# Finer spreading of the PE side work (sum transposes, concept scores and sums, output products, searches) over the key-tile steps of the attention loop, with the matching ACT and DVE waits and the tail

A Trainium2 kernel in raw Bass, reviewed for correctness before it was run.

## The reference

~~~python
import numpy as np
import jax
import jax.numpy as jnp
def _softmax(x, axis=-1):
    return jax.nn.softmax(x, axis=axis)
def _gelu(x):
    return jax.nn.gelu(x, approximate=True)
def _silu(x):
    return jax.nn.silu(x)
def _sigmoid(x):
    return jax.nn.sigmoid(x)
def _layernorm(x, axis=-1, eps=1e-5):
    m = jnp.mean(x, axis=axis, keepdims=True)
    v = jnp.var(x, axis=axis, keepdims=True)
    return (x - m) / jnp.sqrt(v + eps)
def _scatter_add(tgt, idx, src, axis=0):
    return tgt.at[idx].add(src)
def _segment_sum(src, seg, n):
    return jax.ops.segment_sum(src, seg, n)
kernel_name = 'mk_conv_seq_d1_conv_nchw512_4b6f95'
def setup_inputs(seed: int = 0):
    np.random.seed(seed)
    _w = jnp.asarray
    def _rec_inputs():
        import jax
        import jax.numpy as jnp
        _gk = jax.random.key(seed)
        x = -0.0003929 + 0.9999 * jax.random.normal(jax.random.fold_in(_gk, 1), (8, 512, 64, 64), jnp.float32)
        return x
    x = _rec_inputs()
    def _L0_conv_setup():
        import jax, jax.numpy as jnp
        import numpy as np
        LATENT_CH = 64
        def conv1x1(x, w):
            gain = 1.0 / np.sqrt(w.shape[1])
            return jnp.einsum('bchw,oc->bohw', x, w * gain)
        def casual_attention(q, k, v):
            score = jnp.einsum('bcn,bcm->bnm', q, k)
            score = jax.nn.softmax(score, axis=-1)
            return jnp.einsum('bnm,bcm->bnc', score, v)
        key = jax.random.key(seed)
        ks = jax.random.split(key, 8)
        B, C, H, W = (8, 512, 64, 64)
        L, P = (LATENT_CH, 256)
        return {'feature_map': jax.random.normal(ks[0], (B, C, H, W), jnp.float32), 'concepts': jax.random.normal(ks[1], (P, L), jnp.float32), 'w_theta': jax.random.normal(ks[2], (L, C), jnp.float32), 'w_phi': jax.random.normal(ks[3], (L, C), jnp.float32), 'w_g': jax.random.normal(ks[4], (L, C), jnp.float32), 'w_o': jax.random.normal(ks[5], (C, L), jnp.float32), 'gamma_sa': jnp.float32(0.1), 'gamma_moca': jnp.float32(0.1)}
    _L0_conv_all = _L0_conv_setup()
    _L0_conv_in = {k: v for k, v in _L0_conv_all.items() if k in ('concepts', 'w_theta', 'w_phi', 'w_g', 'w_o', 'gamma_sa', 'gamma_moca', )}
    del _L0_conv_all
    return {
        "x": x,
        "L0_conv_concepts": _L0_conv_in["concepts"],
        "L0_conv_w_theta": _L0_conv_in["w_theta"],
        "L0_conv_w_phi": _L0_conv_in["w_phi"],
        "L0_conv_w_g": _L0_conv_in["w_g"],
        "L0_conv_w_o": _L0_conv_in["w_o"],
        "L0_conv_gamma_sa": _L0_conv_in["gamma_sa"],
        "L0_conv_gamma_moca": _L0_conv_in["gamma_moca"],
    }
def reference(x, L0_conv_concepts, L0_conv_w_theta, L0_conv_w_phi, L0_conv_w_g, L0_conv_w_o, L0_conv_gamma_sa, L0_conv_gamma_moca):
    import jax
    import jax.numpy as jnp
    def _L0_conv_ref(feature_map, concepts, w_theta, w_phi, w_g, w_o, gamma_sa, gamma_moca):
        import jax, jax.numpy as jnp
        import numpy as np
        LATENT_CH = 64
        def conv1x1(x, w):
            gain = 1.0 / np.sqrt(w.shape[1])
            return jnp.einsum('bchw,oc->bohw', x, w * gain)
        def casual_attention(q, k, v):
            score = jnp.einsum('bcn,bcm->bnm', q, k)
            score = jax.nn.softmax(score, axis=-1)
            return jnp.einsum('bnm,bcm->bnc', score, v)
        B, C, H, W = feature_map.shape
        L = LATENT_CH
        HW = H * W
        th = conv1x1(feature_map, w_theta).reshape(B, L, HW)
        ph = conv1x1(feature_map, w_phi).reshape(B, L, HW)
        g = conv1x1(feature_map, w_g).reshape(B, L, HW)
        lat = casual_attention(th, ph, g).reshape(B, L, H, W)
        sa_out = gamma_sa * conv1x1(lat, w_o) + feature_map
        enc = conv1x1(sa_out, w_theta).reshape(B, L, HW)
        phi_c = concepts.T[None]
        phi_c = jnp.broadcast_to(phi_c, (B, L, concepts.shape[0]))
        lat2 = casual_attention(enc, phi_c, phi_c).reshape(B, L, H, W)
        out = gamma_moca * conv1x1(lat2, w_o) + sa_out
        return out
    def _gn(v, G=32, eps=1e-5):
        B_, C_, H_, W_ = v.shape
        g = v.reshape(B_, G, C_ // G, H_, W_)
        m = jnp.mean(g, axis=(2, 3, 4), keepdims=True)
        s = jnp.var(g, axis=(2, 3, 4), keepdims=True)
        return ((g - m) / jnp.sqrt(s + eps)).reshape(v.shape)
    def _ln_c(v, eps=1e-6):
        m = jnp.mean(v, axis=1, keepdims=True)
        s = jnp.var(v, axis=1, keepdims=True)
        return (v - m) / jnp.sqrt(s + eps)
    def _ln_t(v, eps=1e-5):
        m = jnp.mean(v, axis=-1, keepdims=True)
        s = jnp.var(v, axis=-1, keepdims=True)
        return (v - m) / jnp.sqrt(s + eps)
    def _to_tokens(v):
        B_, C_, H_, W_ = v.shape
        return v.reshape(B_, C_, H_ * W_).transpose(0, 2, 1)
    def _from_tokens(t, like):
        B_, C_, H_, W_ = like.shape
        return t.transpose(0, 2, 1).reshape(B_, C_, H_, W_)
    x = _L0_conv_ref(x, L0_conv_concepts, L0_conv_w_theta, L0_conv_w_phi, L0_conv_w_g, L0_conv_w_o, L0_conv_gamma_sa, L0_conv_gamma_moca)
    return x
_drawn_inputs = setup_inputs
def setup_inputs(seed=0):
    import zlib
    import numpy as np
    out = dict(_drawn_inputs(seed))
    spreads = {}
    factors = {}
    for name, (base, spread) in spreads.items():
        noise = np.random.default_rng([zlib.crc32(name.encode()), seed]).standard_normal(out[name].shape)
        drawn = base * np.exp(spread * noise) if base else spread * noise
        out[name] = jnp.asarray(drawn.astype(out[name].dtype))
    for name, factor in factors.items():
        out[name] = (out[name] * factor).astype(out[name].dtype)
    return out
~~~

## The kernel before

This version passed the check below.

Parts that the change does not touch are left out, as marked.

~~~python
import math
import concourse.bass as bass
from concourse import mybir
from contextlib import ExitStack
BATCH, CH, LATENT, CONCEPTS = 8, 512, 64, 256
PIXELS = 64 * 64
PART = 128
BLOCK = 512
BLOCKS = PIXELS // BLOCK
SUBS = BLOCK // PART
KTILES = CH // PART
KEYTILES = PIXELS // PART
CTILES = CONCEPTS // PART
XSLOTS = 2
NE = 4
NL = 2
XPOOL = 2
PAIRS = BLOCKS // 2
LEAD = 3
SEARCHES = BLOCKS * SUBS
SHIFT_STEP = 26
SEARCHED = [min(SEARCHES, -(-(t + 1) * SEARCHES // 25)) for t in range(KEYTILES)]
SETUP_STEPS = 6
FIRST = 1
SEARCH_BANKS = 4
# ... lines 26 to 34 left out
def attention_kernel(nc, x, w_thetaphi, w_g, w_o_t, w_o, concepts_t, concepts, gamma_sa, gamma_moca, consts, out):
    fp32 = mybir.dt.float32
    fp32r = mybir.dt.float32r
    ALU = mybir.AluOpType
    ACT = mybir.ActivationFunctionType
    AX = mybir.AxisListType
# ... lines 41 to 43 left out
    lat_dram = nc.dram_tensor("lat_scratch", (BATCH, PIXELS * LATENT), fp32).ap()
    clat_dram = nc.dram_tensor("clat_scratch", (BATCH, PIXELS * LATENT), fp32).ap()
# ... lines 46 to 50 left out
    with ctx:
        def sb(name, shape, dt=fp32):
            return ctx.enter_context(nc.sbuf_tensor(name, shape, dt))
        def bank(name, shape=(PART, 512)):
            return ctx.enter_context(nc.psum_tensor(name, list(shape), fp32))
        def sem(name):
            return ctx.enter_context(nc.semaphore(name))
# ... lines 58 to 321 left out
        def _(pool):
# ... lines 323 to 337 left out
            def lat_step(n1, lane=lanes[0]):
                pool.wait_ge(lat_high, n1 + 1)
                nc.gpsimd.tensor_tensor(lane.lat_split[64:128, :], lane.lat_in[64:128, :],
                                        raw(lane.lat_split[64:128, :]), ALU.subtract).then_inc(lat_low, 1)
            def mix_step(n2, had, lane=lanes[0]):
                pool.wait_ge(lane.mix_loaded, 64 * (had + 1))
                nc.gpsimd.tensor_tensor(lane.mix_in[:, 0, :], lane.mix_in[:, 0, :], lane.mix_in[:, 1, :], ALU.add)\
                    .then_inc(mix_added, 1)
            def mix_low_step(n2, lane=lanes[0]):
                pool.wait_ge(mix_high, n2 + 1)
                nc.gpsimd.tensor_tensor(lane.mix_split[64:128, :], lane.mix_in[64:128, 0, :],
                                        raw(lane.mix_split[64:128, :]), ALU.subtract).then_inc(mix_low, 1)
            def attend(b, j, parity, side, first=False, last=False):
                n = b * BLOCKS + j
                for t in range(KEYTILES):
                    split_probs(b, j, t)
                    if side >= 1 and t == POOL_CONCEPT:
                        pool.wait_ge(probs_low_ready, n * KEYTILES + t + 1)
                        lat_step(n - BLOCKS)
                        pool.wait_ge(lat_low, n - BLOCKS + 1 + FIRST)
                    if side >= 2 and t == POOL_OUTPUT["mix"]:
                        mix_step(n - 2 * BLOCKS, n - 2 * BLOCKS)
                    if side >= 2 and t == POOL_OUTPUT["low"]:
                        pool.wait_ge(probs_low_ready, n * KEYTILES + t + 1)
                        mix_low_step(n - 2 * BLOCKS)
                        pool.wait_ge(mix_low, n - 2 * BLOCKS + 1 + FIRST)
            def tail(pair, concept):
                blocks = list(tail_blocks(pair, concept))
                pool.wait_ge(mix_low, blocks[0][3] + FIRST)
                if concept:
                    for lane, j, n1, n2, had1, had2 in blocks:
# ... lines 369 to 373 left out
                for lane, j, n1, n2, had1, had2 in blocks:
                    mix_low_step(n2, lane)
                    pool.wait_ge(mix_low, n2 + 1 + FIRST)
            split_x(0, 0)
            schedule(pool.Fori, project, attend, lambda b: None, tail)
        @block.scalar
        def _(act):
            def split_x(kb, slot):
                act.wait_ge(x_loaded[slot], 16 * (kb // XSLOTS + 1))
                nc.scalar.activation(x_high[:, slot, :, :], x_in[:, slot, :, :], ACT.Copy).then_inc(x_high_ready, 1)
            def copy_values(b, j):
                kb = b * BLOCKS + j
                act.wait_ge(g_turned, kb + 1)
                nc.scalar.activation(values[:, tiles_of(j), 0:LATENT], g_by_key, ACT.Copy)\
                    .then_inc(values_high_ready, 1)
            def project(b, j, parity):
                kb = b * BLOCKS + j
                if not (isinstance(j, int) and j == 0):
# ... lines 392 to 394 left out
                tp = score_bank[parity]
                act.wait_ge(thetaphi_ready, kb + 1)
                nc.scalar.activation(keys_high[0:64, block_cols(j)], tp[64:128, :], ACT.Copy)
                nc.scalar.activation(keys_high[64:128, block_cols(j)], tp[64:128, :], ACT.Copy)
                nc.scalar.activation(queries_flat[0:64, q_cols(b, j)], tp[0:64, :], ACT.Copy)
                nc.scalar.activation(queries_shift[0:64, block_cols(j)], tp[0:64, :], ACT.Copy)\
                    .then_inc(high_ready, 1)
                act.wait_ge(g_ready, kb + 1)
                if not (isinstance(kb, int) and kb == 0):
                    act.wait_ge(g_turned, kb)
                nc.scalar.activation(g_parts[:, :], side_bank[0][:, :], ACT.Copy).then_inc(g_copied, 1)
                if splits_ahead(b, j):
                    act.wait_ge(x_loaded[parity], x_count(b, j + XSLOTS))
                    nc.scalar.activation(x_high[:, parity, :, :], x_in[:, parity, :, :], ACT.Copy)\
                        .then_inc(x_high_ready, 1)
            def copy_sums(b, j):
                kb = b * BLOCKS + j
                act.wait_ge(probs_used, (kb + 1) * KEYTILES)
                act.wait_ge(sums_turned, kb + FIRST)
                nc.scalar.activation(sums_t[:, :], sum_bank[:, :], ACT.Copy).then_inc(sums_copied, 1)
            def copy_shift(b, j):
                act.wait_ge(shift_ready, b * BLOCKS + j + 1)
                nc.scalar.activation(queries_shift[64:65, block_cols(j)], max_bank[0][0:1, :], ACT.Copy)\
                    .then_inc(shift_taken, 1)
            def exp_scores(b, j, t):
                n = (b * BLOCKS + j) * KEYTILES + t
                started = not (isinstance(n, int) and n < NE)
                act.wait_ge(scores_ready, n + 1)
                if started:
                    act.wait_ge(probs_low_ready, n - NE + 1)
                    act.wait_ge(probs_added, n - NE + 1)
                nc.scalar.activation(probs[:, t % NE, :], score_bank[t % 2][:, :], ACT.Exp).then_inc(probs_ready, 1)
                if started:
                    act.wait_ge(probs_used, n - NE + 1)
                nc.scalar.activation(probs_high[:, t % NE, :], score_bank[t % 2][:, :], ACT.Exp)\
                    .then_inc(probs_high_ready, 1)
            def concept_step(step, n1, had, lane=lanes[0], banks=side_bank):
                if step == "lat":
                    act.wait_ge(lane.lat_loaded, 32 * (had + 1))
                    nc.scalar.activation(lane.lat_split[:, :], lane.lat_in[:, :], ACT.Copy).then_inc(lat_high, 1)
                if step == "enc":
                    act.wait_ge(enc_ready, n1 + 1)
                    nc.scalar.activation(lane.cqueries[0:64, :], banks[0][0:64, :], ACT.Copy)
                    nc.scalar.activation(lane.cqueries_shift[0:64, :], banks[0][0:64, :], ACT.Copy)\
                        .then_inc(enc_high, 1)
                if step == "shift":
                    act.wait_ge(cshift_ready, n1 + 1)
                    nc.scalar.activation(lane.cqueries_shift[64:65, :], banks[0][0:1, :], ACT.Copy)\
                        .then_inc(cshift_taken, 1)
                if step == "probs":
                    for t in range(CTILES):
                        act.wait_ge(cscores_ready, CTILES * n1 + t + 1)
                        nc.scalar.activation(lane.cprobs[:, t, :], banks[1 - t][:, :], ACT.Exp)\
                            .then_inc(cprobs_ready, 1)
                if step == "sums":
                    act.wait_ge(csums_ready, n1 + 1)
                    nc.scalar.activation(lane.csums_t[:, :], banks[1][0:LATENT + 1, :], ACT.Copy)\
                        .then_inc(csums_copied, 1)
            def output_step(n2, lane=lanes[0]):
                act.wait_ge(mix_added, n2 + 1)
                nc.scalar.activation(lane.mix_split[:, :], lane.mix_in[:, 0, :], ACT.Copy).then_inc(mix_high, 1)
            def attend(b, j, parity, side, first=False, last=False):
                n = b * BLOCKS + j
                if first:
                    copy_values(b, BLOCKS - 1)
                    copy_shift(b, 0)
                for t in range(KEYTILES):
                    if t == LEAD - 1 and not first:
# ... lines 463 to 470 left out
            def tail(pair, concept):
# ... lines 472 to 475 left out
                if concept:
                    act.wait_ge(enc_ready, blocks[0][2])
                    concept_steps("lat")
                    concept_steps("enc")
                act.wait_ge(resid_ready, KTILES * blocks[0][3])
                for lane, j, n1, n2, had1, had2 in blocks:
                    output_step(n2, lane)
# ... lines 483 to 489 left out
        def _(dve):
            steps = [0]
            def then(ins):
                steps[0] += 1
                ins.then_inc(setup_dve, 1)
                dve.wait_ge(setup_dve, steps[0])
            def split_x(kb, slot):
                dve.wait_ge(x_high_ready, kb + 1)
                nc.vector.tensor_tensor(x_low[:, XPOOL:KTILES, :], x_in[:, slot, XPOOL:KTILES, :],
                                        raw(x_high[:, slot, XPOOL:KTILES, :]), ALU.subtract).then_inc(x_low_dve, 1)
            gain = float(1.0 / math.sqrt(CH))
            out_gain = float(1.0 / math.sqrt(LATENT))
# ... lines 502 to 504 left out
            for i, buffer in enumerate(released):
                nc.vector.memset(tile_max[:, i // BLOCKS, i % BLOCKS:i % BLOCKS + 1], 0.0).then_inc(buffer, FIRST)
            nc.vector.memset(tile_max[:, SUBS - 1, :], 0.0).then_inc(max_taken, SEARCH_BANKS)
            nc.vector.memset(raw(keys_low[64:128, :]), 0.0)
            nc.vector.memset(raw(queries_shift[64:128, :]), 0.0)
# ... lines 510 to 515 left out
            split_x(0, 0)
            dve.wait_ge(consts_in, 16)
            nc.vector.tensor_scalar(neg_ident[:, :], ident[:, :], -1.0, None, ALU.mult)
            for half in (0, 64):
                for folded in (fold, fold_r):
                    nc.vector.tensor_copy(folded[half:half + 64, :], ident[half:half + 64, half:half + 64])
            dve.wait_ge(weights_in, 16 * 10)
            nc.vector.tensor_scalar(raw_tp[:, :, :], raw_tp[:, :, :], gain, None, ALU.mult)
            nc.vector.tensor_scalar(raw_g[:, :, :], raw_g[:, :, :], gain, None, ALU.mult)
# ... lines 525 to 537 left out
            assert steps[0] == SETUP_STEPS
            dve.wait_ge(setup_pe, 1)
            product = side_bank[0][0:64, 0:LATENT]
            nc.vector.tensor_copy(w_to_high[0:64, :], product)
# ... lines 542 to 545 left out
            def take_max(entry, out, searched):
                dve.wait_ge(max_ready, entry + 1)
                nc.vector.reduce_max(out, searched[:, :], AX.X).then_inc(max_taken, 1)
            def finish_max(kb):
                dve.wait_ge(max_taken, (kb + 1) * SEARCHES + SEARCH_BANKS)
                nc.vector.tensor_reduce(row_max[:, :], tile_max[:, :, :], AX.X, ALU.max).then_inc(row_max_ready, 1)
            def first_search(b, j):
                for s in range(SUBS):
                    at = slice(j, j + 1) if isinstance(j, int) else ds(j, 1)
                    take_max(b * BLOCKS * SEARCHES + j * SUBS + s, tile_max[:, s, at], first_search_bank[s])
            def low_values(b, j):
                kb = b * BLOCKS + j
                dve.wait_ge(values_high_ready, kb + 1)
                nc.vector.tensor_tensor(values[:, tiles_of(j), LATENT:PART], g_by_key,
                                        raw(values[:, tiles_of(j), 0:LATENT]), ALU.subtract)\
                    .then_inc(values_ready, 1)
            def project(b, j, parity):
                kb = b * BLOCKS + j
                tp = score_bank[parity]
# ... lines 565 to 567 left out
                elif not (isinstance(b, int) and b == 0):
                    normalize(b - 1, BLOCKS - 1)
                dve.wait_ge(high_ready, kb + 1)
                nc.vector.tensor_tensor(queries_flat[64:128, q_cols(b, j)], tp[0:64, :],
                                        raw(queries_flat[0:64, q_cols(b, j)]), ALU.subtract)
                nc.vector.tensor_tensor(keys_low[0:64, block_cols(j)], tp[64:128, :],
                                        raw(keys_high[64:128, block_cols(j)]), ALU.subtract).then_inc(low_ready, 1)
                if has_next(b, j):
                    dve.wait_ge(g_ready, kb + 1)
                    split_x(kb + 1, 1 - parity)
            def add_probs(b, j, t):
                kb = b * BLOCKS + j
                n = kb * KEYTILES + t
                if t == 0:
                    return
                dve.wait_ge(probs_ready, n + 1)
                if t == 1:
                    if not (isinstance(kb, int) and kb == 0):
                        dve.wait_ge(probs_added, kb * KEYTILES)
                    nc.vector.tensor_tensor(total_bank[:, :], probs[:, 0, :], probs[:, 1, :], ALU.add)\
                        .then_inc(probs_added, 2)
                    return
                dve.wait_ge(probs_added, n)
                if t == KEYTILES - 1:
                    dve.wait_ge(sums_turned, kb + FIRST)
                nc.vector.tensor_tensor(total[:, :] if t == KEYTILES - 1 else total_bank[:, :], total_bank[:, :],
                                        probs[:, t % NE, :], ALU.add).then_inc(probs_added, 1)
            def normalize(b, j):
                kb = b * BLOCKS + j
                turned = side_bank[1][:, 0:SUBS * (LATENT + 1)].rearrange("p (s c) -> p s c", s=SUBS)
                dve.wait_ge(sums_turned, kb + 1 + FIRST)
                nc.vector.reciprocal(inv[:, :], turned[:, :, LATENT]).then_inc(inv_ready, 1)
                dve.wait_ge(inv_ready, kb + 1)
                dve.wait_ge(lat_stored, 16 * kb + FIRST)
                nc.vector.tensor_tensor(lat_out[:, :, :], turned[:, :, 0:LATENT],
                                        inv[:, :].unsqueeze(2).to_broadcast([PART, SUBS, LATENT]), ALU.mult)\
                    .then_inc(lat_ready, 1)
            def concept_step(step, n1, had, lane=lanes[0], banks=side_bank):
                if step == "enc":
                    dve.wait_ge(enc_high, n1 + 1)
                    nc.vector.tensor_tensor(lane.cqueries[64:128, :], banks[0][0:64, :],
                                            raw(lane.cqueries[0:64, :]), ALU.subtract).then_inc(enc_low, 1)
                if step == "max":
                    for i in range(2):
                        dve.wait_ge(cmax_ready, 2 * n1 + i + 1)
                        nc.vector.tensor_reduce(lane.crow_max[:, 2 * i:2 * i + 2],
                                                banks[i][:, :].rearrange("p (s m) -> p s m", s=2),
                                                AX.X, ALU.max).then_inc(crow_max_ready, 1)
                if step == "normalize":
                    turned = banks[0][:, 0:SUBS * (LATENT + 1)].rearrange("p (s c) -> p s c", s=SUBS)
                    dve.wait_ge(csums_turned, n1 + 1)
                    nc.vector.reciprocal(lane.cinv[:, :], turned[:, :, LATENT]).then_inc(cinv_ready, 1)
                    dve.wait_ge(cinv_ready, n1 + 1)
                    dve.wait_ge(lane.clat_stored, 16 * had + FIRST)
                    nc.vector.tensor_tensor(lane.clat_out[:, :, :], turned[:, :, 0:LATENT],
                                            lane.cinv[:, :].unsqueeze(2).to_broadcast([PART, SUBS, LATENT]),
                                            ALU.mult).then_inc(clat_ready, 1)
            def output_step(step, n2, had, lane=lanes[0], banks=side_bank):
                for k in (step, step + 1):
                    if k == 0:
                        dve.wait_ge(lane.resid_loaded, 16 * (had + 1))
                    dve.wait_ge(resid_ready, KTILES * n2 + k + 1)
                    nc.vector.tensor_tensor(lane.resid[:, k, :], lane.resid[:, k, :], banks[1 - k % 2][:, :],
                                            ALU.add).then_inc(resid_added, 1)
            def attend(b, j, parity, side, first=False, last=False):
                n = b * BLOCKS + j
                if first:
                    first_search(b, BLOCKS - 1)
                    finish_max(n)
                    low_values(b, BLOCKS - 1)
                done = 0
                for t in range(KEYTILES):
                    add_probs(b, j, t)
                    if not last:
                        for i in range(done, SEARCHED[t]):
                            take_max((n + 1) * SEARCHES + i, tile_max[:, i % SUBS, i // SUBS:i // SUBS + 1],
                                     max_bank[i % 2])
                        if done < SEARCHES == SEARCHED[t]:
                            finish_max(n + 1)
                        done = SEARCHED[t]
                    if t == TURN_STEP and not first:
                        normalize(b, j - 1)
                    if side >= 1 and t in DVE_CONCEPT:
                        concept_step(DVE_CONCEPT[t], n - BLOCKS, n - BLOCKS)
                    if side >= 2 and t in DVE_OUTPUT:
                        output_step(DVE_OUTPUT[t], n - 2 * BLOCKS, n - 2 * BLOCKS)
            def tail(pair, concept):
                blocks = list(tail_blocks(pair, concept))
                def concept_steps(step):
                    for i, (lane, j, n1, n2, had1, had2) in enumerate(blocks):
                        concept_step(step, n1, had1, lane, tail_banks[i])
                if concept:
                    concept_steps("enc")
                    concept_steps("max")
                for i, (lane, j, n1, n2, had1, had2) in enumerate(blocks):
                    for step in (0, 2):
                        output_step(step, n2, had2, lane, tail_out_banks[i])
                if concept:
                    concept_steps("normalize")
            def finish(b):
                normalize(b, BLOCKS - 1)
                if is_last(b):
                    nc.vector.memset(raw(lanes[1].cqueries_shift[64:128, :]), 0.0)
            schedule(dve.Fori, project, attend, finish, tail)
        @block.tensor
        def _(pe):
            mm = nc.tensor.matmul
            pe.wait_ge(setup_dve, SETUP_STEPS)
            for k in range(KTILES):
                last = mm(side_bank[0][0:64, 0:LATENT], raw_o[:, k, :], raw_tp[:, k, 0:LATENT],
                          start=k == 0, stop=k == KTILES - 1)
            last.then_inc(setup_pe, 1)
            pe.wait_ge(setup_ready, 1)
            def first_search(b, j, s):
# ... lines 682 to 684 left out
                mm(first_search_bank[s][:, :], search_q[:, 0, s * PART:(s + 1) * PART], keys_high[:, block_cols(j)],
                   start=True, stop=True).then_inc(max_ready, 1)
            def search(kb, parity, i):
                entry = kb * SEARCHES + i
                pe.wait_ge(max_taken, entry - 1 + SEARCH_BANKS)
# ... lines 690 to 692 left out
            def shift_row(kb):
                pe.wait_ge(row_max_ready, kb + 1)
                for s in range(SUBS):
                    last = mm(max_bank[0][0:1, s * PART:(s + 1) * PART], row_max[:, s:s + 1], neg_ident[:, :],
                              start=True, stop=True)
                last.then_inc(shift_ready, 1)
            def turn_g(b, j):
                kb = b * BLOCKS + j
                pe.wait_ge(g_copied, kb + 1)
                pe.wait_ge(values_ready, kb + FIRST)
                for s in range(SUBS):
                    last = mm(side_bank[1][:, s * LATENT:(s + 1) * LATENT], g_parts[:, s * PART:(s + 1) * PART],
                              fold[:, :], start=True, stop=True)
                last.then_inc(g_turned, 1)
            def project(b, j, parity):
                kb = b * BLOCKS + j
                first = isinstance(j, int) and j == 0
                tp, g = score_bank[parity], side_bank[0]
                high = x_high[:, parity, :, :]
                def product(out, weights, part, start=False, stop=False):
                    for k in range(KTILES):
                        last = mm(out[:, :], weights[:, k, :], part[:, k, :],
# ... lines 715 to 722 left out
                if first:
                    pe.wait_ge(lat_ready, b * BLOCKS + FIRST)
                    if not isinstance(b, int) or b > 1:
                        pe.wait_ge(clat_ready, (b - 1) * BLOCKS + FIRST)
# ... lines 727 to 736 left out
                pe.wait_ge(x_low_dve, kb + 1)
                product(tp, w_tp_high, x_low, stop=True).then_inc(thetaphi_ready, 1)
                if not first:
                    first_search(b, j - 1, 2)
                product(g, w_g_split, x_low, stop=True).then_inc(g_ready, 1)
                if not first:
                    first_search(b, j - 1, 3)
            def score(b, j, t):
                mm(score_bank[t % 2][:, :], keys_high[:, t * PART:(t + 1) * PART], queries_flat[:, q_cols(b, j)],
                   start=True, stop=False)
                mm(score_bank[t % 2][:, :], keys_low[:, t * PART:(t + 1) * PART], queries_shift[:, block_cols(j)],
                   start=False, stop=True).then_inc(scores_ready, 1)
            def turn(b, j):
                kb = b * BLOCKS + j
                pe.wait_ge(sums_copied, kb + 1 + FIRST)
                pe.wait_ge(probs_added, (kb + 1) * KEYTILES)
                pe.wait_ge(lat_ready, kb + FIRST)
                for s in range(SUBS):
                    at = s * (LATENT + 1)
                    mm(side_bank[1][:, at:at + LATENT], sums_t[:, s * PART:(s + 1) * PART], fold[:, :],
                       start=True, stop=True)
                    last = mm(side_bank[1][:, at + LATENT:at + LATENT + 1], total[:, s * PART:(s + 1) * PART],
                              ones[:, :], start=True, stop=True)
                last.then_inc(sums_turned, 1)
            def concept_step(step, b1, j, lane=lanes[0], banks=side_bank):
                n1 = b1 * BLOCKS + j
                if step == "enc":
                    pe.wait_ge(lat_low, n1 + 1 + FIRST)
                    mm(banks[0][0:64, :], w_to_high[:, :], lane.lat_split[:, :], start=True, stop=False)
                    mm(banks[0][0:64, :], w_to_low[:, :], lane.lat_split[:, :], start=False, stop=False)
                    mm(banks[0][0:64, :], fold_r[:, :], queries_flat[:, q_cols(b1, j)],
                       start=False, stop=True).then_inc(enc_ready, 1)
                if step == "max":
                    pe.wait_ge(enc_low, n1 + 1)
                    for i in range(2):
                        for h in range(2):
                            s = 2 * i + h
                            last = mm(banks[i][:, h * CONCEPTS:(h + 1) * CONCEPTS],
                                      lane.cqueries[:, s * PART:(s + 1) * PART], ckeys_high[:, :],
                                      start=True, stop=True)
                        last.then_inc(cmax_ready, 1)
                if step == "shift":
                    pe.wait_ge(crow_max_ready, 2 * (n1 + 1))
                    for s in range(SUBS):
                        last = mm(banks[0][0:1, s * PART:(s + 1) * PART], lane.crow_max[:, s:s + 1],
                                  neg_ident[:, :], start=True, stop=True)
                    last.then_inc(cshift_ready, 1)
                if step == "scores":
                    pe.wait_ge(cshift_taken, n1 + 1)
                    for t in range(CTILES):
                        mm(banks[1 - t][:, :], ckeys_high[:, t * PART:(t + 1) * PART], lane.cqueries[:, :],
                           start=True, stop=False)
                        mm(banks[1 - t][:, :], ckeys_low[:, t * PART:(t + 1) * PART], lane.cqueries_shift[:, :],
                           start=False, stop=True).then_inc(cscores_ready, 1)
                if step == "sums":
                    pe.wait_ge(cprobs_ready, CTILES * (n1 + 1))
                    for t in range(CTILES):
                        last = mm(banks[1][0:LATENT + 1, :], cvalues[:, t, :], lane.cprobs[:, t, :],
                                  start=t == 0, stop=t == CTILES - 1)
                    last.then_inc(csums_ready, 1)
                if step == "turn":
                    pe.wait_ge(csums_copied, n1 + 1)
                    for s in range(SUBS):
                        last = nc.tensor.transpose(banks[0][:, s * (LATENT + 1):(s + 1) * (LATENT + 1)],
                                                   lane.csums_t[:, s * PART:(s + 1) * PART],
                                                   ident[0:LATENT + 1, 0:LATENT + 1])
                    last.then_inc(csums_turned, 1)
            def output_step(step, n2, lane=lanes[0], banks=side_bank):
                for k in (step, step + 1):
                    if k == 0:
                        pe.wait_ge(mix_low, n2 + 1 + FIRST)
                    if k >= 2:
                        pe.wait_ge(resid_added, KTILES * n2 + k - 1 + FIRST)
                    mm(banks[1 - k % 2][:, :], w_ot_high[:, k * PART:(k + 1) * PART], lane.mix_split[:, :],
                       start=True, stop=False)
                    mm(banks[1 - k % 2][:, :], w_ot_low[:, k * PART:(k + 1) * PART], lane.mix_split[:, :],
                       start=False, stop=True).then_inc(resid_ready, 1)
            def attend(b, j, parity, side, first=False, last=False):
                kb = b * BLOCKS + j
                if first:
                    for s in range(SUBS):
                        first_search(b, BLOCKS - 1, s)
                    turn_g(b, BLOCKS - 1)
                    shift_row(kb)
                    pe.wait_ge(low_ready, (b + 1) * BLOCKS + FIRST)
                    pe.wait_ge(shift_taken, kb + 1)
                    pe.wait_ge(values_ready, (b + 1) * BLOCKS + FIRST)
                    for t in range(LEAD):
                        if t >= 2:
                            pe.wait_ge(probs_high_ready, kb * KEYTILES + t - 1)
                        score(b, 0, t)
                done = 0
                for t in range(KEYTILES):
                    n = kb * KEYTILES + t
                    ahead = t + LEAD
                    if ahead < KEYTILES or not last:
                        if ahead == KEYTILES:
                            pe.wait_ge(shift_taken, kb + 2)
                        pe.wait_ge(probs_high_ready, n + LEAD - 1)
                        if ahead < KEYTILES:
                            score(b, j, ahead)
                        else:
                            score(b, j + 1, ahead - KEYTILES)
                    if not last:
                        if t == 0:
                            pe.wait_ge(search_q_loaded[1 - parity], 16 * (b * (BLOCKS // 2) + (j + 1) // 2 + 1))
                        for i in range(done, SEARCHED[t]):
                            search(kb + 1, 1 - parity, i)
                        done = SEARCHED[t]
                        if t == SHIFT_STEP:
                            shift_row(kb + 1)
                    if t == 0:
                        pe.wait_ge(sums_copied, kb + FIRST)
                    pe.wait_ge(probs_high_ready, n + 1)
                    mm(sum_bank[:, :], values[:, t, :], probs_high[:, t % NE, :], start=t == 0, stop=False)
                    pe.wait_ge(probs_low_ready, n + 1)
                    mm(sum_bank[:, :], values[:, t, :], probs_low[:, t % NL, :],
                       start=False, stop=t == KEYTILES - 1).then_inc(probs_used, 1)
                    if t == TURN_STEP - 1 and not first:
                        if side >= 2:
                            pe.wait_ge(resid_added, KTILES * (kb - 2 * BLOCKS) + FIRST)
                        turn(b, j - 1)
                    if side >= 1 and t in PE_CONCEPT:
                        if PE_CONCEPT[t] == "enc":
                            pe.wait_ge(clat_ready, kb - BLOCKS + FIRST)
                            if side >= 2:
                                pe.wait_ge(resid_added, KTILES * (kb - 2 * BLOCKS) + FIRST)
                        if PE_CONCEPT[t] == "max":
                            pe.wait_ge(lat_ready, kb + FIRST)
                        concept_step(PE_CONCEPT[t], b - 1, j)
                    if side >= 2 and t in PE_OUTPUT:
                        if PE_OUTPUT[t] == 0:
                            pe.wait_ge(clat_ready, kb - BLOCKS + 1 + FIRST)
                        output_step(PE_OUTPUT[t], kb - 2 * BLOCKS)
            def finish(b):
                if not isinstance(b, int) or b > 1:
                    pe.wait_ge(resid_added, KTILES * BLOCKS * (b - 1) + FIRST)
                turn(b, BLOCKS - 1)
            def tail(pair, concept):
                blocks = list(tail_blocks(pair, concept))
                def concept_steps(step):
                    for i, (lane, j, n1, n2, had1, had2) in enumerate(blocks):
                        concept_step(step, BATCH - 1, j, lane, tail_banks[i])
                def output_steps(i):
                    lane, j, n1, n2, had1, had2 = blocks[i]
                    for step in (0, 2):
                        output_step(step, n2, lane, tail_out_banks[i])
                pe.wait_ge(resid_added, KTILES * blocks[0][3] + FIRST)
                if concept:
                    pe.wait_ge(lat_ready, BATCH * BLOCKS + FIRST)
                    pe.wait_ge(clat_ready, blocks[0][2] + FIRST)
                    concept_steps("enc")
                    concept_steps("max")
                output_steps(0)
                if concept:
                    concept_steps("shift")
                output_steps(1)
                if concept:
                    for step in ("scores", "sums", "turn"):
                        concept_steps(step)
            schedule(pe.Fori, project, attend, finish, tail)
TURN_STEP = 3
PE_CONCEPT = {8: "enc", 12: "max", 15: "shift", 18: "scores", 21: "sums", 24: "turn"}
ACT_CONCEPT = {4: "lat", 12: "enc", 19: "shift", 22: "probs", 25: "sums"}
DVE_CONCEPT = {10: "enc", 13: "max", 25: "normalize"}
POOL_CONCEPT = 5
PE_OUTPUT = {27: 0, 30: 2}
POOL_OUTPUT = {"mix": 9, "low": 14}
ACT_OUTPUT = 13
DVE_OUTPUT = {28: 0, 31: 2}
def kernel(x, L0_conv_concepts, L0_conv_w_theta, L0_conv_w_phi, L0_conv_w_g, L0_conv_w_o,
           L0_conv_gamma_sa, L0_conv_gamma_moca):
    import numpy as np
    import concourse.bacc as bacc
    from concourse import mybir
    from concourse.bass_utils import run_bass_kernel_spmd
    def by_partition(a):
        return np.ascontiguousarray(a.reshape(-1, PART, a.shape[1]).transpose(1, 0, 2))
    x = np.ascontiguousarray(x)
    theta, phi, g, w_o = (np.asarray(a) for a in (L0_conv_w_theta, L0_conv_w_phi, L0_conv_w_g, L0_conv_w_o))
    concepts = np.asarray(L0_conv_concepts)
    arrays = {
# ... lines 919 to 930 left out
    args = {n: nc.dram_tensor(f"in_{n}", a.shape, mybir.dt.from_np(a.dtype), kind="ExternalInput").ap()
            for n, a in arrays.items()}
    out = nc.dram_tensor("out_0", (BATCH, CH, PIXELS), mybir.dt.float32, kind="ExternalOutput").ap()
# ... lines 934 to 937 left out
~~~

## The change

The change breaks the tensor engine's side work into smaller pieces, so that no key-tile step carries a long burst between two score products. The sum transposes go one sub-block at a time over steps 2 to 5. The concept scores and sums go one concept tile per step, the output products one channel tile per step, and the second search of a step moves behind the sum products. The step tables, the DVE's output and normalize steps, the count behind `csums_ready` and the tail's step list follow the finer pieces.

~~~diff
--- before.py
+++ after.py
@@ -446,9 +446,9 @@
                         act.wait_ge(cscores_ready, CTILES * n1 + t + 1)
                         nc.scalar.activation(lane.cprobs[:, t, :], banks[1 - t][:, :], ACT.Exp)\
                             .then_inc(cprobs_ready, 1)
                 if step == "sums":
-                    act.wait_ge(csums_ready, n1 + 1)
+                    act.wait_ge(csums_ready, CTILES * (n1 + 1))
                     nc.scalar.activation(lane.csums_t[:, :], banks[1][0:LATENT + 1, :], ACT.Copy)\
                         .then_inc(csums_copied, 1)
             def output_step(n2, lane=lanes[0]):
                 act.wait_ge(mix_added, n2 + 1)
@@ -621,15 +621,14 @@
                     dve.wait_ge(lane.clat_stored, 16 * had + FIRST)
                     nc.vector.tensor_tensor(lane.clat_out[:, :, :], turned[:, :, 0:LATENT],
                                             lane.cinv[:, :].unsqueeze(2).to_broadcast([PART, SUBS, LATENT]),
                                             ALU.mult).then_inc(clat_ready, 1)
-            def output_step(step, n2, had, lane=lanes[0], banks=side_bank):
-                for k in (step, step + 1):
-                    if k == 0:
-                        dve.wait_ge(lane.resid_loaded, 16 * (had + 1))
-                    dve.wait_ge(resid_ready, KTILES * n2 + k + 1)
-                    nc.vector.tensor_tensor(lane.resid[:, k, :], lane.resid[:, k, :], banks[1 - k % 2][:, :],
-                                            ALU.add).then_inc(resid_added, 1)
+            def output_step(k, n2, had, lane=lanes[0], banks=side_bank):
+                if k == 0:
+                    dve.wait_ge(lane.resid_loaded, 16 * (had + 1))
+                dve.wait_ge(resid_ready, KTILES * n2 + k + 1)
+                nc.vector.tensor_tensor(lane.resid[:, k, :], lane.resid[:, k, :], banks[1 - k % 2][:, :],
+                                        ALU.add).then_inc(resid_added, 1)
             def attend(b, j, parity, side, first=False, last=False):
                 n = b * BLOCKS + j
                 if first:
                     first_search(b, BLOCKS - 1)
@@ -644,9 +643,9 @@
                                      max_bank[i % 2])
                         if done < SEARCHES == SEARCHED[t]:
                             finish_max(n + 1)
                         done = SEARCHED[t]
-                    if t == TURN_STEP and not first:
+                    if t == DVE_TURN and not first:
                         normalize(b, j - 1)
                     if side >= 1 and t in DVE_CONCEPT:
                         concept_step(DVE_CONCEPT[t], n - BLOCKS, n - BLOCKS)
                     if side >= 2 and t in DVE_OUTPUT:
@@ -659,10 +658,10 @@
                 if concept:
                     concept_steps("enc")
                     concept_steps("max")
                 for i, (lane, j, n1, n2, had1, had2) in enumerate(blocks):
-                    for step in (0, 2):
-                        output_step(step, n2, had2, lane, tail_out_banks[i])
+                    for k in range(KTILES):
+                        output_step(k, n2, had2, lane, tail_out_banks[i])
                 if concept:
                     concept_steps("normalize")
             def finish(b):
                 normalize(b, BLOCKS - 1)
@@ -745,20 +744,21 @@
                 mm(score_bank[t % 2][:, :], keys_high[:, t * PART:(t + 1) * PART], queries_flat[:, q_cols(b, j)],
                    start=True, stop=False)
                 mm(score_bank[t % 2][:, :], keys_low[:, t * PART:(t + 1) * PART], queries_shift[:, block_cols(j)],
                    start=False, stop=True).then_inc(scores_ready, 1)
-            def turn(b, j):
-                kb = b * BLOCKS + j
-                pe.wait_ge(sums_copied, kb + 1 + FIRST)
-                pe.wait_ge(probs_added, (kb + 1) * KEYTILES)
-                pe.wait_ge(lat_ready, kb + FIRST)
-                for s in range(SUBS):
-                    at = s * (LATENT + 1)
-                    mm(side_bank[1][:, at:at + LATENT], sums_t[:, s * PART:(s + 1) * PART], fold[:, :],
-                       start=True, stop=True)
-                    last = mm(side_bank[1][:, at + LATENT:at + LATENT + 1], total[:, s * PART:(s + 1) * PART],
-                              ones[:, :], start=True, stop=True)
-                last.then_inc(sums_turned, 1)
+            def turn(b, j, s):
+                kb = b * BLOCKS + j
+                if s == 0:
+                    pe.wait_ge(sums_copied, kb + 1 + FIRST)
+                    pe.wait_ge(probs_added, (kb + 1) * KEYTILES)
+                    pe.wait_ge(lat_ready, kb + FIRST)
+                at = s * (LATENT + 1)
+                mm(side_bank[1][:, at:at + LATENT], sums_t[:, s * PART:(s + 1) * PART], fold[:, :],
+                   start=True, stop=True)
+                last = mm(side_bank[1][:, at + LATENT:at + LATENT + 1], total[:, s * PART:(s + 1) * PART],
+                          ones[:, :], start=True, stop=True)
+                if s == SUBS - 1:
+                    last.then_inc(sums_turned, 1)
             def concept_step(step, b1, j, lane=lanes[0], banks=side_bank):
                 n1 = b1 * BLOCKS + j
                 if step == "enc":
                     pe.wait_ge(lat_low, n1 + 1 + FIRST)
@@ -780,38 +780,36 @@
                     for s in range(SUBS):
                         last = mm(banks[0][0:1, s * PART:(s + 1) * PART], lane.crow_max[:, s:s + 1],
                                   neg_ident[:, :], start=True, stop=True)
                     last.then_inc(cshift_ready, 1)
-                if step == "scores":
+                if step in ("scores 0", "scores 1"):
+                    t = int(step[-1])
                     pe.wait_ge(cshift_taken, n1 + 1)
-                    for t in range(CTILES):
-                        mm(banks[1 - t][:, :], ckeys_high[:, t * PART:(t + 1) * PART], lane.cqueries[:, :],
-                           start=True, stop=False)
-                        mm(banks[1 - t][:, :], ckeys_low[:, t * PART:(t + 1) * PART], lane.cqueries_shift[:, :],
-                           start=False, stop=True).then_inc(cscores_ready, 1)
-                if step == "sums":
+                    mm(banks[1 - t][:, :], ckeys_high[:, t * PART:(t + 1) * PART], lane.cqueries[:, :],
+                       start=True, stop=False)
+                    mm(banks[1 - t][:, :], ckeys_low[:, t * PART:(t + 1) * PART], lane.cqueries_shift[:, :],
+                       start=False, stop=True).then_inc(cscores_ready, 1)
+                if step in ("sums 0", "sums 1"):
+                    t = int(step[-1])
                     pe.wait_ge(cprobs_ready, CTILES * (n1 + 1))
-                    for t in range(CTILES):
-                        last = mm(banks[1][0:LATENT + 1, :], cvalues[:, t, :], lane.cprobs[:, t, :],
-                                  start=t == 0, stop=t == CTILES - 1)
-                    last.then_inc(csums_ready, 1)
+                    mm(banks[1][0:LATENT + 1, :], cvalues[:, t, :], lane.cprobs[:, t, :],
+                       start=t == 0, stop=t == CTILES - 1).then_inc(csums_ready, 1)
                 if step == "turn":
                     pe.wait_ge(csums_copied, n1 + 1)
                     for s in range(SUBS):
                         last = nc.tensor.transpose(banks[0][:, s * (LATENT + 1):(s + 1) * (LATENT + 1)],
                                                    lane.csums_t[:, s * PART:(s + 1) * PART],
                                                    ident[0:LATENT + 1, 0:LATENT + 1])
                     last.then_inc(csums_turned, 1)
-            def output_step(step, n2, lane=lanes[0], banks=side_bank):
-                for k in (step, step + 1):
-                    if k == 0:
-                        pe.wait_ge(mix_low, n2 + 1 + FIRST)
-                    if k >= 2:
-                        pe.wait_ge(resid_added, KTILES * n2 + k - 1 + FIRST)
-                    mm(banks[1 - k % 2][:, :], w_ot_high[:, k * PART:(k + 1) * PART], lane.mix_split[:, :],
-                       start=True, stop=False)
-                    mm(banks[1 - k % 2][:, :], w_ot_low[:, k * PART:(k + 1) * PART], lane.mix_split[:, :],
-                       start=False, stop=True).then_inc(resid_ready, 1)
+            def output_step(k, n2, lane=lanes[0], banks=side_bank):
+                if k == 0:
+                    pe.wait_ge(mix_low, n2 + 1 + FIRST)
+                if k >= 2:
+                    pe.wait_ge(resid_added, KTILES * n2 + k - 1 + FIRST)
+                mm(banks[1 - k % 2][:, :], w_ot_high[:, k * PART:(k + 1) * PART], lane.mix_split[:, :],
+                   start=True, stop=False)
+                mm(banks[1 - k % 2][:, :], w_ot_low[:, k * PART:(k + 1) * PART], lane.mix_split[:, :],
+                   start=False, stop=True).then_inc(resid_ready, 1)
             def attend(b, j, parity, side, first=False, last=False):
                 kb = b * BLOCKS + j
                 if first:
                     for s in range(SUBS):
@@ -839,11 +837,10 @@
                             score(b, j + 1, ahead - KEYTILES)
                     if not last:
                         if t == 0:
                             pe.wait_ge(search_q_loaded[1 - parity], 16 * (b * (BLOCKS // 2) + (j + 1) // 2 + 1))
-                        for i in range(done, SEARCHED[t]):
-                            search(kb + 1, 1 - parity, i)
-                        done = SEARCHED[t]
+                        if done < SEARCHED[t]:
+                            search(kb + 1, 1 - parity, done)
                         if t == SHIFT_STEP:
                             shift_row(kb + 1)
                     if t == 0:
                         pe.wait_ge(sums_copied, kb + FIRST)
@@ -851,12 +848,16 @@
                     mm(sum_bank[:, :], values[:, t, :], probs_high[:, t % NE, :], start=t == 0, stop=False)
                     pe.wait_ge(probs_low_ready, n + 1)
                     mm(sum_bank[:, :], values[:, t, :], probs_low[:, t % NL, :],
                        start=False, stop=t == KEYTILES - 1).then_inc(probs_used, 1)
-                    if t == TURN_STEP - 1 and not first:
-                        if side >= 2:
+                    if not last:
+                        for i in range(done + 1, SEARCHED[t]):
+                            search(kb + 1, 1 - parity, i)
+                        done = SEARCHED[t]
+                    if t in PE_TURN and not first:
+                        if side >= 2 and PE_TURN[t] == 0:
                             pe.wait_ge(resid_added, KTILES * (kb - 2 * BLOCKS) + FIRST)
-                        turn(b, j - 1)
+                        turn(b, j - 1, PE_TURN[t])
                     if side >= 1 and t in PE_CONCEPT:
                         if PE_CONCEPT[t] == "enc":
                             pe.wait_ge(clat_ready, kb - BLOCKS + FIRST)
                             if side >= 2:
@@ -864,24 +865,25 @@
                         if PE_CONCEPT[t] == "max":
                             pe.wait_ge(lat_ready, kb + FIRST)
                         concept_step(PE_CONCEPT[t], b - 1, j)
                     if side >= 2 and t in PE_OUTPUT:
-                        if PE_OUTPUT[t] == 0:
+                        if PE_OUTPUT[t] == 1:
                             pe.wait_ge(clat_ready, kb - BLOCKS + 1 + FIRST)
                         output_step(PE_OUTPUT[t], kb - 2 * BLOCKS)
             def finish(b):
                 if not isinstance(b, int) or b > 1:
                     pe.wait_ge(resid_added, KTILES * BLOCKS * (b - 1) + FIRST)
-                turn(b, BLOCKS - 1)
+                for s in range(SUBS):
+                    turn(b, BLOCKS - 1, s)
             def tail(pair, concept):
                 blocks = list(tail_blocks(pair, concept))
                 def concept_steps(step):
                     for i, (lane, j, n1, n2, had1, had2) in enumerate(blocks):
                         concept_step(step, BATCH - 1, j, lane, tail_banks[i])
                 def output_steps(i):
                     lane, j, n1, n2, had1, had2 = blocks[i]
-                    for step in (0, 2):
-                        output_step(step, n2, lane, tail_out_banks[i])
+                    for k in range(KTILES):
+                        output_step(k, n2, lane, tail_out_banks[i])
                 pe.wait_ge(resid_added, KTILES * blocks[0][3] + FIRST)
                 if concept:
                     pe.wait_ge(lat_ready, BATCH * BLOCKS + FIRST)
                     pe.wait_ge(clat_ready, blocks[0][2] + FIRST)
@@ -891,20 +893,22 @@
                 if concept:
                     concept_steps("shift")
                 output_steps(1)
                 if concept:
-                    for step in ("scores", "sums", "turn"):
+                    for step in ("scores 0", "scores 1", "sums 0", "sums 1", "turn"):
                         concept_steps(step)
             schedule(pe.Fori, project, attend, finish, tail)
-TURN_STEP = 3
-PE_CONCEPT = {8: "enc", 12: "max", 15: "shift", 18: "scores", 21: "sums", 24: "turn"}
+DVE_TURN = 6
+PE_TURN = {2: 0, 3: 1, 4: 2, 5: 3}
+PE_CONCEPT = {8: "enc", 12: "max", 15: "shift", 18: "scores 0", 19: "scores 1", 21: "sums 0", 22: "sums 1",
+              25: "turn"}
 ACT_CONCEPT = {4: "lat", 12: "enc", 19: "shift", 22: "probs", 25: "sums"}
 DVE_CONCEPT = {10: "enc", 13: "max", 25: "normalize"}
 POOL_CONCEPT = 5
-PE_OUTPUT = {27: 0, 30: 2}
+PE_OUTPUT = {26: 0, 27: 1, 29: 2, 30: 3}
 POOL_OUTPUT = {"mix": 9, "low": 14}
 ACT_OUTPUT = 13
-DVE_OUTPUT = {28: 0, 31: 2}
+DVE_OUTPUT = {27: 0, 29: 1, 30: 2, 31: 3}
 def kernel(x, L0_conv_concepts, L0_conv_w_theta, L0_conv_w_phi, L0_conv_w_g, L0_conv_w_o,
            L0_conv_gamma_sa, L0_conv_gamma_moca):
     import numpy as np
     import concourse.bacc as bacc
~~~

## The check

The check is the build for the chip, then a run in the instruction-level simulator with its race detector on. The run must end, and the outputs must be finite and agree with the reference within bounds. The ways it can end:

A. it passes
B. a data race: two accesses to the same memory (SBUF, PSUM or DRAM) that nothing orders, a PSUM bank conflict among them
C. a semaphore race: a wait that different increments can meet, or an increment or clear that is not ordered with a wait and can change what the wait sees
D. deadlock or hang: instructions wait on each other for ever, whether the build finds the cycle, the simulator stops, or the run times out
E. NaN or inf turns up in an output or on the way
F. wrong values: finite, but they differ from the reference by more than the check allows
G. a read of memory that was never written or still holds another tile's data, or an access out of bounds
H. the build refuses the kernel: no space, an operand or instruction that the hardware rules do not allow, or a check of the builder such as low-precision accumulation
I. the chip stops the program with an error

## The review, before the run

**Searches.** `SEARCHED` begins 2, 3, 4, 6 and reaches 32 at t=24. The first search of a step is issued before the sums and `range(done + 1, SEARCHED[t])` after them, so none is lost or repeated. `search` still waits for `max_taken` at `entry - 1 + SEARCH_BANKS`. A late search at t needs only earlier takes. The DVE at t needs PE only up to t, and PE at t needs `probs_added` only from about t-3. No cycle.

**Turn pieces.** Piece 0 carries every wait, including `resid_added` when `side >= 2`. `sums_turned` rises once, on the last product of piece 3. The DVE's write of `total` and ACT's `copy_sums` write of `sums_t` still wait for `sums_turned`. `normalize` at DVE step 6 needs PE step 5, which needs nothing from DVE step 6. `max` at step 12 still waits for `lat_ready` before reusing `side_bank[1]`. The DMA queue is not shown; a store behind the later `lat_ready` that blocks a load for ACT step 4 would hang, but nothing visible suggests it.

**Concept pieces in the main loop.** There is one lane and one block at a time.
- Scores 0 and 1 at steps 18 and 19 raise `cscores_ready` to 2·n1+1 and 2·n1+2, as ACT expects.
- Sums 0 and 1 at steps 21 and 22 raise `csums_ready` to 2·(n1+1), which matches the new ACT wait.
- The open accumulation in `banks[1]` shares its bank with no other group between the two steps.
- `turn` at step 25 follows ACT step 25, because PE's score at that step already needs exp 26. Safe.

**Output pieces in the main loop.**
- k=0 at step 26 writes `banks[1]` after `csums_copied`.
- k=1 at step 27 writes `banks[0]`, and the `clat_ready` wait moved with it.
- k=2 needs the k=0 add (DVE 27), and k=3 needs the k=1 add (DVE 29).
- DVE 30 and 31 follow PE 29 and 30. Safe.

**Tail.** This deserves the least trust. Here `concept_steps(step)` runs each step for two lanes before the next step, and `cscores_ready` and `csums_ready` are shared by the lanes. Let lane 0 hold block n and lane 1 hold n+1. The old "scores" step issued L0 t0, L0 t1, L1 t0, L1 t1, so counts 2n+1 to 2n+4 matched `CTILES * n1 + t + 1`. The new list `("scores 0", "scores 1", "sums 0", "sums 1", "turn")` gives:

| count | old | new |
|---|---|---|
| 2n+1 | L0 t0 | L0 t0 |
| 2n+2 | L0 t1 | L1 t0 |
| 2n+3 | L1 t0 | L0 t1 |
| 2n+4 | L1 t1 | L1 t1 |

ACT's "probs" step still waits for `CTILES * n1 + t + 1`. For lane 0, t=1 that is 2n+2, which now means lane 1's tile 0 is done. ACT then reads `banks[1 - t]`, bank 0 of lane 0's pair, while PE may be starting or running "scores 1" of lane 0 into it.

Nothing else orders the two. PE's "scores 1" waits only for `cshift_taken`, and the `cprobs_ready` wait comes later, at the sums. By the Trainium skill's PSUM page, PE writing a bank and quadrant that ScalarE is reading is a collision, and the reader mostly gets wrong data. Timing does not hide it either: the first exp covers 512 columns, about 0.6 µs, so the second starts close to when PE reaches that bank.

The sums repeat the fault. The new order raises `csums_ready` for L0 t0, L1 t0, L0 t1, L1 t1. ACT's lane 0 wait of `CTILES * (n1 + 1)` = 2n+2 is met before lane 0's second accumulating product.

Every increment comes from PE in program order, so each wait has one definite meeting increment. This is a data race on PSUM, not a semaphore race. All increments still arrive, so it does not hang. The output loops in the tail keep k in order 0 to 3 per lane and are safe.

**Shapes and build.** Operands and slices are unchanged. `TURN_STEP` is gone and no shown line still uses it.

Chances: A 4%, B 86%, C 2%, D 3%, E 1%, F 3%, G 0.5%, H 0.5%, I 0%.

Forecast: B

## The result

The version failed with a data race.

~~~text
PsumBankConflict: PSUM bank conflict (core 0): Activation READ(side_bank0) and the earlier PE WRITE(side_bank0) both use PSUM bank 6, partitions 0-31, and nothing orders them: the earlier instruction is PE instruction #14152 and engine Activation is only synchronized with PE instructions through #14150. Two engines may not access one 2048-byte PSUM bank within the same 32-partition quadrant at the same time, reads included and whether or not their bytes overlap (here partitions 0-127 on PE and 0-127 on Activation): the bank is one single-ported RAM per partition and the hardware does not arbitrate. On trn2 the NEFF runs to completion and NRT reports TRAINIUM_NC_ERROR_TYPE_PSUM_COLLISION (NRT_EXEC_COMPLETED_WITH_ERR, code 1004), a colliding read can return corrupted data and a colliding Activation or DVE write is mostly dropped; measured for every pairing of a PE write, an Activation read or write and a DVE read or write in one block, clean across quadrants and across banks. Order the two with a semaphore wait, or put them on different banks. (neuron-cc's scheduler fences such pairs, in a pass concourse does not run; Tile serializes the accesses to each PSUM bank.)
Prior Instruction I-22346 :  PE Matmult out=[dt.float32@side_bank0_set:[[512, 128], [1, 512]]] in=[dt.float32r@cqueries_shift_set:[[512, 128], [1, 512]], dt.float32r@ckeys_low_set+128:[[256, 128], [1, 128]]] start_tensor_calc=False stop_tensor_calc=True tile_size=(128, 128) tile_position=(0, 0)  update:S[cscores_ready]++1
Current Instruction I-8904 : ACT Activation wait:S[cscores_ready]>=R[Activation_tmp_8901] out=[dt.float32@cprobs_set+512:[[1024, 128], [1, 512]]] in=[dt.float32@side_bank0_set:[[512, 128], [1, 512]], 0, 1, 0] func=ActivationFunctionType.Exp  update:S[cprobs_ready]++1
~~~

## The repair

A later version passed the same check. Against the failing version:

~~~diff
--- before.py
+++ after.py
@@ -870,38 +870,40 @@
                             pe.wait_ge(clat_ready, kb - BLOCKS + 1 + FIRST)
                         output_step(PE_OUTPUT[t], kb - 2 * BLOCKS)
             def finish(b):
                 if not isinstance(b, int) or b > 1:
                     pe.wait_ge(resid_added, KTILES * BLOCKS * (b - 1) + FIRST)
                 for s in range(SUBS):
                     turn(b, BLOCKS - 1, s)
             def tail(pair, concept):
                 blocks = list(tail_blocks(pair, concept))
-                def concept_steps(step):
+                def concept_steps(*steps):
                     for i, (lane, j, n1, n2, had1, had2) in enumerate(blocks):
-                        concept_step(step, BATCH - 1, j, lane, tail_banks[i])
+                        for step in steps:
+                            concept_step(step, BATCH - 1, j, lane, tail_banks[i])
                 def output_steps(i):
                     lane, j, n1, n2, had1, had2 = blocks[i]
                     for k in range(KTILES):
                         output_step(k, n2, lane, tail_out_banks[i])
                 pe.wait_ge(resid_added, KTILES * blocks[0][3] + FIRST)
                 if concept:
                     pe.wait_ge(lat_ready, BATCH * BLOCKS + FIRST)
                     pe.wait_ge(clat_ready, blocks[0][2] + FIRST)
                     concept_steps("enc")
                     concept_steps("max")
                 output_steps(0)
                 if concept:
                     concept_steps("shift")
                 output_steps(1)
                 if concept:
-                    for step in ("scores 0", "scores 1", "sums 0", "sums 1", "turn"):
-                        concept_steps(step)
+                    concept_steps("scores 0", "scores 1")
+                    concept_steps("sums 0", "sums 1")
+                    concept_steps("turn")
             schedule(pe.Fori, project, attend, finish, tail)
 DVE_TURN = 6
 PE_TURN = {2: 0, 3: 1, 4: 2, 5: 3}
 PE_CONCEPT = {8: "enc", 12: "max", 15: "shift", 18: "scores 0", 19: "scores 1", 21: "sums 0", 22: "sums 1",
               25: "turn"}
 ACT_CONCEPT = {4: "lat", 12: "enc", 19: "shift", 22: "probs", 25: "sums"}
 DVE_CONCEPT = {10: "enc", 13: "max", 25: "normalize"}
 POOL_CONCEPT = 5
 PE_OUTPUT = {26: 0, 27: 1, 29: 2, 30: 3}
~~~

## Which parts matter

Each of these was run through the same check:

- only the part of the repair at lines 879 to 881 (from `def concept_steps(step):`) of the failing version: failed with a data race, as before

## Why

**The fault.** `cscores_ready` and `csums_ready` are single counters shared by both lanes of the tail, and ACT names a score tile by its count alone: `act.wait_ge(cscores_ready, CTILES * n1 + t + 1)`. Those counts assume that PE finishes both tiles of one block before the next block starts.

The change split "scores" into "scores 0" and "scores 1". The tail then walks them with `for step in ("scores 0", "scores 1", "sums 0", "sums 1", "turn")`. At that point `concept_steps(step)` loops over the lanes inside each step, so the split turned the order inside out.

Let lane 0 hold block n and lane 1 block n+1. Before the change the increments were L0 t0, L0 t1, L1 t0, L1 t1. Afterwards they are L0 t0, L1 t0, L0 t1, L1 t1. ACT's wait for lane 0, t=1 is still 2n+2, which is now raised by lane 1's tile 0. The other three waits stay sufficient: 2n+1 is L0 t0, 2n+3 comes after L1 t0, and 2n+4 is L1 t1.

**The message.** It shows exactly that one access:
- The ACT instruction writes `cprobs_set+512`, which is tile t=1, and reads `side_bank0`, which is `banks[1 - t]`.
- The PE instruction reads `ckeys_low_set+128`, the t=1 slice, with `stop_tensor_calc=True`. It is the second product of "scores 1", into the same bank.
- ACT is synchronized with PE through #14150, two instructions short of #14152. "scores 1" has two products, so #14150 is consistent with lane 1's tile-0 increment, if the waits take no numbers of their own.

PE's only wait in "scores 1" is `cshift_taken`. Nothing there holds PE back from the bank or ACT back from the read.

Every increment of the counter comes from PE in program order, so each wait has one definite increment that meets it. That increment simply belongs to the wrong tile, which makes the failure a data race.

**The sums.** The same inversion hits `csums_ready`. ACT waits for `CTILES * (n1 + 1)`, which is 2n+2 for lane 0. In the failing order that is lane 1's first product, before lane 0's "sums 1". The tool stopped at the score race, so this second one follows from the counts only. No message shown reports it.

**The repair.** `concept_steps(*steps)` puts the lanes outside and the steps inside. The calls `concept_steps("scores 0", "scores 1")` and `concept_steps("sums 0", "sums 1")` restore L0 0, L0 1, L1 0, L1 1 for both counters, so 2n+2 again means that lane 0 is complete. This is a cure: the wait now covers the product that writes the bank.

The run of parts agrees. The new helper alone, with the failing version's one-step calls, failed with a data race as before, because a one-element `steps` gives the failing order. The grouped calls do the work; the helper only makes them possible. `concept_steps("turn")` keeps that step as it was.

The main loop's split steps, the split output products, the turn pieces and the moved searches are untouched by the repair and passed with it. In the main loop the concept steps work on one block at a time, so tile order and counts agree.

**Not settled.** No run grouped the scores but left the sums apart. Keeping the interleaved order and giving each lane its own counters would also fit the evidence (not run).

## On a chip

Harm on a chip is likely where the timing lets the two overlap: the Trainium skill's page "PSUM — Partial Sum Buffer" says that a TensorE write and a ScalarE read of one bank and quadrant at once raise `PSUM_COLLISION`, and that the read mostly returns wrong data. An exp that runs before the product finishes can also take old or partial contents of the bank, by the order in the code. How often the two would meet in time is not shown by any run.

## The review in hindsight

The review forecast B and named the place and mechanism that the tool reported. The deciding step was the old/new table of counts for two lanes in the tail, set against ACT's unchanged wait: "For lane 0, t=1 that is 2n+2, which now means lane 1's tile 0 is done." It then looked for another order between the two engines and found that "scores 1" waits only for `cshift_taken`, while the `cprobs_ready` wait comes later. It also separated a data race from a semaphore race by noting that every increment comes from PE in program order.

The main loop was rightly cleared by the same count for a single block. The second instance, on the sums, follows from the code, though no message shown reports it. The remark that "Timing does not hide it either" is an estimate that the verdict did not need, because the check calls two accesses to the same memory that nothing orders a data race, and the message names the missing order.

## What to carry to other kernels

When one step that raises a counter several times is split into steps, look at every caller that loops over lanes or blocks around it: splitting the step can swap the loop nest and so change which increment is the k-th. Write out the increments in issue order for two lanes and put each consumer's wait value beside the increment that meets it. A total that still matches does not show that each wait covers its own data. The main loop with one block in flight can be right while a tail with two blocks and the same counters is wrong.
